# A change to a kernel

A Trainium2 kernel in raw Bass. Each change is traced through the code before it is run; then its result is given, and at the end why.

## The inputs

The reference program's inputs, by name, type and shape:

~~~text
L0_attn_x: float32 [4, 256, 256]
L0_attn_Wq: float32 [256, 256]
L0_attn_bq: float32 [256]
L0_attn_Wk: float32 [256, 256]
L0_attn_bk: float32 [256]
L0_attn_Wv: float32 [256, 256]
L0_attn_bv: float32 [256]
L0_attn_Wo: float32 [256, 256]
L0_attn_bo: float32 [256]
L0_ffn_router_weight: float32 [64, 256]
L0_ffn_gate_up_proj: float32 [64, 256, 192]
L0_ffn_down_proj: float32 [64, 96, 256]
L0_c: float32 [4, 256]
L0_wmod: float32 [256, 1536]
~~~

## The kernel

This version passes the check below. Parts that the changes do not touch are left out, as marked.

~~~python
import concourse.bass as bass
from concourse import mybir
from contextlib import ExitStack
def adaln_moe_program(nc, x, wqkvT, bias, woT, routerT, gate_up, down, cond, wmod,
                      rope, consts, token_ids, out):
    FP32, BF16, FP16 = mybir.dt.float32, mybir.dt.bfloat16, mybir.dt.float16
    I32, U32 = mybir.dt.int32, mybir.dt.uint32
    ACT, ALU, AX = mybir.ActivationFunctionType, mybir.AluOpType, mybir.AxisListType
    B, S, H = x.shape
    P = 128
    TPB = S // P
    HC = H // P
    NH = 16
    D = H // NH
    E, _, GU = gate_up.shape
    I = GU // 2
    K = 8
    CAP = 128
    TOK = B * S
    SLOTS = E * CAP
    ROW = H + 4
    NACC = 4
    ACCROWS = TOK + CAP
    EW = HC * (GU + 1) + H
    EARLY = 32
    GRP = 8
    SCALE = 1.0 / float(D) ** 0.5
    EPS = 1e-5
    FAR = -3.0e38
    BIGSLOT = 2 * SLOTS
    slot_rows = nc.dram_tensor("slot_rows", [SLOTS, ROW], FP32, kind="Internal").ap()
    sums = [nc.dram_tensor(f"sum{a}", [ACCROWS, H], FP32, kind="Internal").ap() for a in range(NACC)]
    LAST = GRP
    mod_dram = nc.dram_tensor("mod_rows", [B, 6 * H], FP32, kind="Internal").ap()
    ctx = ExitStack()
    with ctx:
        def sb(name, shape, dt=FP32):
            return ctx.enter_context(nc.sbuf_tensor(name, shape, dt))
        def sem(name):
            return ctx.enter_context(nc.semaphore(name))
        arena = sb("arena", [P, E * EW])
        x_sb = sb("x_sb", [P, B * TPB, H])
        gbB = sb("gbB", [P, B, H])
        rows = sb("rows", [P, TPB, ROW])
        cst = sb("cst", [P, 4 * P + NH + E])
        ident = cst[:, 0:P]
        tok = sb("tok", [P, B * TPB + 1], I32)
        router_sb = sb("router_sb", [P, HC, E])
        zero_row = sb("zero_row", [P, ROW])
        expert_w = arena[:, :].rearrange("p (e w) -> p e w", w=EW)
        NXE = 8
        stage = sb("stage", [P, NXE * (ROW + 1) + 2 * HC * CAP + 6 * I + 2 * CAP + NACC * H])
        def region(whole, at, limit):
            cur = [at]
            def take(shape, dt=FP32, parts=P):
                n = 1
                for d in shape:
                    n *= d
                w = n * (2 if dt in (BF16, FP16) else 4) // 4
                v = whole[0:parts, cur[0]:cur[0] + w]
                cur[0] += w
                assert cur[0] <= limit
                v = v if dt == FP32 else v.bitcast(dt)
                names = "abcde"[:len(shape)]
                if len(shape) == 1:
                    return v
                return v.rearrange("p (" + " ".join(names) + ") -> p " + " ".join(names), **dict(zip(names, shape)))
            return take
        ffn = region(stage, 0, stage.shape[1])
        xe = ffn([NXE, ROW])
        xeT = ffn([2, HC * CAP])
        tanhg = ffn([2, I])
        hid0 = ffn([2, I])
        hid = ffn([2, I])
        hidT = ffn([2, CAP], parts=I)
        gatew = ffn([NXE])
        ye = ffn([NACC, H])
        SC = TPB * S - P
        scratch = region(arena, EARLY * EW, E * EW)
        probT = scratch([2, 4 * SC])
        v_aug = scratch([TPB, NH, 32])
        qT = scratch([NH // 2, S], FP16)
        kT = scratch([NH // 2, S], FP16)
# ... lines 84 to 96 left out
        mod_sb = scratch([6 * H], parts=B)
        before = region(arena, EARLY * EW, EARLY * EW + 2 * 4 * SC)
        wmod_sb = before([HC, 6 * H])
        at = EARLY * EW + 2 * 4 * SC + TPB * NH * 32
        before = region(arena, at, at + NH * S)
        bias_p = before([3, P], BF16, parts=4 * H // P)
        at += NH * S // 2 + HC * S + TPB * H + (TPB + 1) * 2 * H + TPB * NH * 4 * D
        before = region(arena, at, at + 8 * H)
        bias_f = before([2, P], parts=4 * H // P)
        at += 2 * 512
        before = region(arena, at, at + 4 * H)
        mod_t = before([2, 2, H], parts=B)
        early = region(stage, 0, stage.shape[1])
        rope_sb = sb("rope_sb", [P, TPB, 2, D])
        ident16 = early([P], FP16)
        identb = early([P], BF16)
        maskb = early([P], BF16)
        maskTb = early([P], BF16)
        prefixb = early([P], BF16)
        onesb = early([P], BF16)
        pickb = early([NH, P], BF16)
        ones3 = early([P], BF16, parts=3)
        bias3 = early([4 * H], BF16, parts=3)
        condT = sb("condT", [P, 4, HC, B])
        modT = sb("modT", [P, 4, B])
        stats = sb("stats", [P, B * TPB, 6])
        mv1 = sb("mv1", [P, B * TPB, 2])
        rs1 = sb("rs1", [P, 4, B * TPB])
        mv2 = sb("mv2", [P, TPB, 2])
        rs2 = sb("rs2", [P, 4, TPB])
        rmax = sb("rmax", [P, TPB, NH])
        negr = early([TPB, NH])
        neg2 = early([TPB, 2, 4, NH], BF16)
        negT = early([S], BF16)
        rden = sb("rden", [P, TPB, NH])
        logit = early([TPB, E])
        logit_rep = early([TPB, E])
        top8 = sb("top8", [P, TPB, K])
        exp8 = sb("exp8", [P, TPB, K])
        sum8 = sb("sum8", [P, TPB])
        sel = early([TPB, E], BF16)
        seen = early([TPB + 1, E], BF16)
        code = early([2, TPB, E])
        code8 = sb("code8", [P, TPB, K])
        slot_idx = sb("slot_idx", [P, TPB, K], U32)
        bank = [ctx.enter_context(nc.psum_tensor(f"bank{i}", [P, 512], FP32)) for i in range(8)]
        bank16 = [b[:, :].bitcast(FP16) for b in bank]
# ... lines 144 to 149 left out
        s_w = sem("attn_weights_loaded")
        s_bias = sem("bias_loaded")
        s_b3 = sem("bias3_moved")
        s_md = sem("mod_stored")
        s_mb = sem("mod_broadcast")
        s_ew = sem("early_experts_loaded")
        s_lw = [sem(f"late_experts_loaded{n}") for n in range(2)]
        s_fill = sem("slots_filled")
        s_zero = sem("zero_row_ready")
        vch = sem("vector_chain")
        ach = sem("scalar_chain")
        gch = sem("gpsimd_chain")
        g_csts = sem("consts_converted")
# ... lines 163 to 204 left out
        a_h2T = sem("h2T_ready")
        p_log = sem("logits_in_bank")
        v_top = sem("top8_ready")
        a_sum = sem("sum8_ready")
        v_sel = sem("picks_ready")
        p_cum = sem("ranks_in_bank")
        v_rank = sem("ranks_bank_free")
        v_slot = sem("slots_ready")
        g_free = sem("rows_free")
        g_scat = sem("rows_scattered")
        g_rcol = sem("router_columns")
        xe_ld = [sem(f"slot_rows_loaded{j}") for j in range(NXE)]
        p_xeT = sem("xeT_in_bank")
        a_xeT = sem("xeT_ready")
        p_gu = sem("gate_up_in_bank")
        a_tg = sem("tanh_gate_ready")
        a_w = sem("gate_weight_ready")
        v_hid = sem("hidden_ready")
        p_hidT = sem("hiddenT_in_bank")
        a_hidT = sem("hiddenT_ready")
        p_ye = sem("expert_out_in_bank")
        v_ye = sem("expert_out_ready")
        added = [sem(f"added{a}") for a in range(NACC)]
        sum_ld = [[sem(f"sums_loaded{n}_{b}") for b in range(B)] for n in range(2)]
        v_out = sem("out_ready")
        s_out = sem("out_stored")
        groups = [[par + 8 * half + 2 * i for i in range(4)] for par in range(2) for half in range(2)]
        row0 = [64 * (g // 2) for g in range(4)]
        part = arena[:, 0:NACC * B * TPB * H].rearrange("p (n b a t h) -> p n b a t h", n=2, b=B, a=2, t=TPB)
        def sum_of(e):
            return e % NACC if e < E - LAST else e % 2
        def adds_before(e, a):
            return sum(1 for n in range(e) if sum_of(n) == a)
        ALL = range(TPB)
        def back_bank(what, alt):
            return bank[{"attT": (6, 3), "o": (7, 1), "h2T": (0, 2), "router": (7, 1)}[what][alt]]
        def tiles(ts):
            return slice(ts[0], ts[-1] + 1)
        def rope_part(t, n):
            return (rope1[:, t, n * H:(n + 1) * H].rearrange("p (h o d) -> p h o d", h=NH, o=1)
                    .broadcast_to([P, NH, 2, D]))
        block = ctx.enter_context(nc.Block())
        def linker(eng, chain):
            n = [0]
            def link(ins):
                n[0] += 1
                ins.then_inc(chain, 1)
                eng.wait_ge(chain, n[0])
            def clear():
                eng.sem_clear(chain)
                n[0] = 0
            return link, clear
        @block.sync
        def _(sp):
            wm = wmod.rearrange("(k p) n -> p k n", p=P)
            xr = x.rearrange("b (t p) h -> p (b t) h", p=P)
            sp.dma_start(condT[:, 0, :, :], cond).then_inc(s_ct, 16)
            sp.dma_start(bias_f[:, 0, :], bias).then_inc(s_bias, 16)
            sp.dma_start(x_sb[:, 0:TPB, :], xr[:, 0:TPB, :]).then_inc(s_x0, 16)
            sp.dma_start(wmod_sb[:, :, 0:2 * H], wm[:, :, 0:2 * H]).then_inc(s_m0, 16)
# ... lines 265 to 270 left out
            sp.dma_start(wo_sb, woT.rearrange("(k p) n -> p k n", p=P)).then_inc(s_w2, 16)
            sp.dma_start(router_sb[:, :, :], routerT.rearrange("(k p) n -> p k n", p=P)).then_inc(s_w2, 16)
            sp.wait_ge(g_bias, 1)
            for third in range(3):
                sp.dma_start(bias3[third:third + 1, :].rearrange("c (k n) -> c k n", n=P),
                             bias_p[:, third, :]).then_inc(s_b3, 16)
            def load_experts(e0, s):
                e1 = e0 + GRP
                for k in range(HC):
                    sp.dma_start(expert_w[:, e0:e1, k * (GU + 1):k * (GU + 1) + GU],
                                 gate_up[e0:e1, k * P:(k + 1) * P, :].rearrange("e p f -> p e f")).then_inc(s, 16)
                sp.dma_start(expert_w[0:I, e0:e1, HC * (GU + 1):EW],
                             down[e0:e1, :, :].rearrange("e i h -> i e h")).then_inc(s, 16)
            sp.wait_ge(s_zero, 1)
            def fill_slots(n):
                sp.dma_start(slot_rows[n * 1024:(n + 1) * 1024, :].rearrange("(e c) r -> c e r", c=CAP),
                             zero_row[:, None, :].broadcast_to([P, 8, ROW])).then_inc(s_fill, 16)
            for n in range(2):
                fill_slots(n)
            sp.wait_ge(v_mod, 1)
            sp.dma_start(mod_dram[:, 2 * H:], mod_sb[:, 2 * H:]).then_inc(s_md, 16)
            sp.wait_ge(s_md, 16)
            sp.dma_start(modB, mod_dram[None, :, 2 * H:5 * H].broadcast_to([P, B, 3 * H])).then_inc(s_mb, 16)
            sp.dma_start(gbB[:, :, :], mod_dram[None, :, 5 * H:6 * H].broadcast_to([P, B, H])).then_inc(s_mb, 16)
            for n in range(2, 8):
                fill_slots(n)
            for a in range(NACC):
                sp.dma_start(sums[a].rearrange("(n p) h -> p n h", p=P),
                             zero_row[:, None, 0:H].broadcast_to([P, ACCROWS // P, H])).then_inc(s_fill, 16)
            for e0 in range(0, EARLY, GRP):
                load_experts(e0, s_ew)
            def load_four(e):
                for k in range(HC):
                    sp.dma_start(expert_w[:, bass.ds(e, 4), k * (GU + 1):k * (GU + 1) + GU],
                                 gate_up[bass.ds(e, 4), k * P:(k + 1) * P, :].rearrange("e p f -> p e f")).then_inc(s_lw[1], 16)
                sp.dma_start(expert_w[0:I, bass.ds(e, 4), HC * (GU + 1):EW],
                             down[bass.ds(e, 4), :, :].rearrange("e i h -> i e h")).then_inc(s_lw[1], 16)
            sp.wait_ge(v_slot, B * TPB)
            late = list(range(EARLY, E, GRP))
            for e0 in late[:2]:
                load_experts(e0, s_lw[0])
            sp.wait_ge(g_scat, 16 * K * B * TPB)
            def load_slots(i, j, first):
                e = GRP * i + j
                if not first:
                    sp.wait_ge(added[j % NACC], 16 * (2 * i - 1 + j // NACC))
                sp.dma_start(xe[:, j, :], slot_rows.rearrange("(e c) r -> c e r", c=CAP)[:, e, :]).then_inc(xe_ld[j], 16)
            for j in range(GRP):
                load_slots(0, j, True)
            with sp.Fori(1, 3) as i:
                for j in range(GRP):
                    load_slots(i, j, False)
                    if j % 4 == 0:
                        load_four(i * GRP + j + E - EARLY // 2 - GRP)
            with sp.Fori(3, E // GRP) as i:
                for j in range(GRP):
                    load_slots(i, j, False)
            for pair in (1, 0):
                for a in (2 * pair, 2 * pair + 1):
                    sp.wait_ge(added[a], 16 * adds_before(E, a))
                for b in range(B):
                    for a in range(2):
                        sp.dma_start(part[:, pair, b, a, :, :],
                                     sums[2 * pair + a][b * S:(b + 1) * S, :].rearrange("(t p) h -> p t h", p=P)
                                     ).then_inc(sum_ld[pair][b], 16)
            for b in range(B):
                sp.wait_ge(v_out, b + 1)
                sp.dma_start(out[b].rearrange("(t p) h -> p t h", p=P), x_sb[:, bass.ts(b, TPB), :]).then_inc(s_out, 16)
            sp.wait_ge(s_out, 16 * B)
        @block.gpsimd
        def _(pool):
            link, clear = linker(pool, gch)
            nc.gpsimd.memset(ones3, 1.0)
            pool.wait_ge(s_bias, 16)
            link(nc.gpsimd.tensor_copy(bias_p[:, 0, :], bias_f[:, 0, :]))
            link(nc.gpsimd.tensor_tensor(bias_f[:, 1, :], bias_f[:, 0, :], bias_p[:, 0, :], ALU.subtract))
            link(nc.gpsimd.tensor_copy(bias_p[:, 1, :], bias_f[:, 1, :]))
            link(nc.gpsimd.tensor_tensor(bias_f[:, 0, :], bias_f[:, 1, :], bias_p[:, 1, :], ALU.subtract))
            nc.gpsimd.tensor_copy(bias_p[:, 2, :], bias_f[:, 0, :]).then_inc(g_bias, 1)
            link(nc.gpsimd.memset(zero_row[:, :], 0.0))
            pool.wait_ge(s_c, 48)
            nc.gpsimd.tensor_copy(zero_row[:, H + 2:H + 3].bitcast(I32), tok[:, B * TPB:B * TPB + 1]).then_inc(s_zero, 1)
            nc.gpsimd.memset(rows[:, :, H + 3:H + 4], 0.0).then_inc(g_free, 1)
            nc.gpsimd.tensor_copy(ident16, ident)
            nc.gpsimd.memset(v_aug, 0.0).then_inc(g_zv, 1)
            pool.wait_ge(g_zv, 1)
            nc.gpsimd.memset(v_aug[:, :, :, D:D + 1], 1.0)
            nc.gpsimd.tensor_copy(identb, ident)
            nc.gpsimd.tensor_copy(maskb, cst[:, P:2 * P]).then_inc(g_csts, 1)
            nc.gpsimd.tensor_copy(maskTb, cst[:, 2 * P:3 * P])
            nc.gpsimd.tensor_copy(prefixb, cst[:, 3 * P:4 * P])
            nc.gpsimd.memset(onesb, 1.0)
            nc.gpsimd.tensor_copy(pickb[:, :, :], cst[:, 4 * P:4 * P + NH, None].broadcast_to([P, NH, P])).then_inc(g_csts, 1)
            pool.wait_ge(s_w2, 32)
            def router_columns(e0, e1):
                for k in range(HC):
                    c = k * (GU + 1) + GU
                    nc.gpsimd.tensor_copy(expert_w[:, e0:e1, c:c + 1],
                                          router_sb[:, k, e0:e1].rearrange("p (e o) -> p e o", o=1)).then_inc(g_rcol, 1)
            router_columns(0, EARLY)
            pool.wait_ge(s_fill, 16 * (8 + NACC))
            def scatter(b):
                for t in range(TPB):
                    pool.wait_ge(v_slot, TPB * b + t + 1)
                    for k in range(K):
                        pool.indirect_dma_start(
                            slot_rows, bass.IndirectOffsetOnAxis(ap=slot_idx[:, t, k:k + 1], axis=0),
                            rows[:, t, :], None, bounds_check=SLOTS - 1, oob_is_err=False).then_inc(g_scat, 16)
            for b in range(B):
                scatter(b)
                pool.wait_ge(g_scat, 16 * K * (b + 1) * TPB)
                if b < B - 1:
                    nc.gpsimd.memset(rows[:, :, H + 3:H + 4], 0.0).then_inc(g_free, 1)
            router_columns(EARLY, E)
            def add_expert(e):
                a, j = sum_of(e), e % GRP
                pool.wait_ge(v_ye, e + 1)
                if adds_before(e, a):
                    pool.wait_ge(added[a], 16 * adds_before(e, a))
                pool.indirect_dma_start(
                    sums[a], bass.IndirectOffsetOnAxis(ap=xe[:, j, H + 2:H + 3].bitcast(U32), axis=0),
                    ye[:, j % NACC, :], None, bounds_check=ACCROWS - 1, oob_is_err=True,
                    compute_op=ALU.add).then_inc(added[a], 16)
            for e in range(E):
                add_expert(e)
        @block.scalar
        def _(act):
            link, clear = linker(act, ach)
            act.wait_ge(s_ct, 16)
            nc.scalar.activation(condT[:, 1, :, :], condT[:, 0, :, :], ACT.Tanh, scale=0.5).then_inc(a_tanh, 1)
            nc.scalar.preload_act_table_set("natural_log_exp_and_others")
            def rstd_guess(rs):
                link(nc.scalar.activation(rs[:, 1, :], rs[:, 0, :], ACT.Ln))
                return nc.scalar.activation(rs[:, 2, :], rs[:, 1, :], ACT.Exp, scale=-0.5)
            act.wait_ge(v_var1, 1)
            rstd_guess(rs1[:, :, 0:TPB]).then_inc(a_rs1, 1)
            act.wait_ge(v_modT, 1)
            def front(it):
                act.wait_ge(p_xnT, it + 1)
                for k in range(HC):
                    nc.scalar.activation(h1T[:, k, :], bank[3][:, k * S:(k + 1) * S], ACT.Identity,
                                         bias=modT[:, k, bass.ts(it, 1)], scale=modT[:, 2 + k, bass.ts(it, 1)]).then_inc(a_h1T, 1)
            def high(it, t):
                act.wait_ge(v_rope, TPB * it + t + 1)
                nc.scalar.activation(q_split[:, t, :, 0:2, :], rope_part(t, 0), ACT.Copy).then_inc(a_hi, 1)
                nc.scalar.activation(k_split[:, t, :, 0::2, :], rope_part(t, 1), ACT.Copy).then_inc(a_hi, 1)
            def softmax(b, it):
                n = 0
                for g in range(4):
                    if g >= 2:
                        act.wait_ge(p_pv, 4 * b + g - 1)
                    for part in range(3):
                        act.wait_ge(p_s2, 12 * b + n + 1)
                        dst = probT[:, g % 2, part * 512:(part + 1) * 512]
                        nc.scalar.activation(dst, bank[4 + n % 3][:, :], ACT.Exp, scale=SCALE).then_inc(a_exp, 1)
# ... lines 426 to 428 left out
                    if g >= 2:
                        half = g - 2
                        act.wait_ge(p_pv, 4 * b + 2 * half + 2)
                        nc.scalar.activation(att_sb[:, half, :], bank[7][:, :], ACT.Copy).then_inc(a_att, 1)
            def v_copy(it):
                act.wait_ge(p_qkv, TPB * (it + 1))
                nc.scalar.activation(v_aug[:, :, :, 0:D], bank[3][:, :].rearrange("p (t h d) -> p t h d", t=TPB, h=NH),
                                     ACT.Copy).then_inc(a_vaug, 1)
            def k_copy(it, t):
                act.wait_ge(p_qkT, 4 * it + 2 * t + 2)
                src = bank16[(0, 3)[t]].rearrange("p (g q) -> p g q", q=P)
                nc.scalar.activation(kT[:, :, t * P:(t + 1) * P], src, ACT.Copy).then_inc(a_kT, 1)
            def att_copy(ts, n, alt):
                act.wait_ge(p_attT, n)
                q = slice(ts[0] * P, (ts[-1] + 1) * P)
                nc.scalar.activation(attT[:, :, q], back_bank("attT", alt)[:, :].rearrange("p (k q) -> p k q", k=HC)[:, :, q],
                                     ACT.Copy).then_inc(a_attT, 1)
            def rstd(ts, n):
                act.wait_ge(v_x2, n)
                rstd_guess(rs2[:, :, tiles(ts)]).then_inc(a_rs2, 1)
            def h2_copy(ts, n, alt):
                act.wait_ge(p_h2T, n)
                q = slice(ts[0] * P, (ts[-1] + 1) * P)
                nc.scalar.activation(h2T[:, :, q], back_bank("h2T", alt)[:, :].rearrange("p (k q) -> p k q", k=HC)[:, :, q],
                                     ACT.Copy).then_inc(a_h2T, 1)
            def exp_sums(ts, n):
                act.wait_ge(v_top, n)
                for t in ts:
                    nc.scalar.activation(exp8[:, t, :], top8[:, t, :], ACT.Exp, bias=rows[:, t, H:H + 1],
                                         accum_out=sum8[:, t:t + 1]).then_inc(a_sum, 1)
            def negs(it):
                act.wait_ge(p_negT, it + 1)
                nc.scalar.activation(negT, bankb[0][:, 0:S], ACT.Copy).then_inc(a_negT, 1)
            front(0)
            act.wait_ge(v_var1, 2)
            rstd_guess(rs1[:, :, TPB:]).then_inc(a_rs1, 1)
            act.wait_ge(p_mod, 1)
            for n in range(1, 3):
                nc.scalar.activation(mod_sb[:, n * 512:(n + 1) * 512], bank[4 + n][0:B, :], ACT.Copy).then_inc(a_mod, 1)
            high(0, 0)
            high(0, 1)
            act.wait_ge(g_csts, 1)
            v_copy(0)
            k_copy(0, 0)
# ... lines 473 to 502 left out
            def expert_steps(i, j, first, last):
                s = GRP * i + j
                if not last:
                    act.wait_ge(p_xeT, s + 1)
                    if not (first and j < 2):
                        act.wait_ge(p_gu, s - 1)
                    nc.scalar.activation(xeT[:, j % 2, :], bank[j % 2][:, 0:HC * CAP], ACT.Copy).then_inc(a_xeT, 1)
                if not (first and j < 1) and not (last and j > 0):
                    q = (j - 1) % GRP
                    act.wait_ge(p_gu, s)
                    if not (first and j < 3):
                        act.wait_ge(v_hid, s - 2)
                    nc.scalar.activation(tanhg[:, q % 2, :], bank[2 + q % 2][:, 0:I], ACT.Tanh, scale=0.5).then_inc(a_tg, 1)
                    if not (first and j < GRP + 1):
                        act.wait_ge(v_ye, s - GRP)
                    nc.scalar.activation(gatew[:, q:q + 1], bank[2 + q % 2][:, GU:GU + 1], ACT.Exp,
                                         bias=xe[:, q, H:H + 1]).then_inc(a_w, 1)
                if not (first and j < 2) and not (last and j > 1):
                    q = (j - 2) % GRP
                    act.wait_ge(p_hidT, s - 1)
                    if not (first and j < 4):
                        act.wait_ge(p_ye, s - 3)
                    nc.scalar.activation(hidT[:, q % 2, :], bank[4 + q % 2][0:I, 0:CAP], ACT.Copy).then_inc(a_hidT, 1)
            for j in range(GRP):
                expert_steps(0, j, True, False)
            with act.Fori(1, E // GRP) as i:
                for j in range(GRP):
                    expert_steps(i, j, False, False)
            for j in range(3):
                expert_steps(E // GRP, j, False, True)
        @block.tensor
        def _(pe):
            mm = nc.tensor.matmul
            pe.wait_ge(v_silu, 1)
            pe.wait_ge(s_m0, 16)
            for n in range(4):
                for k in range(HC):
                    last = mm(bank[4][:, n * B:(n + 1) * B], wmod_sb[:, k, n * P:(n + 1) * P], condT[:, 3, k, :],
                              start=k == 0, stop=k == HC - 1)
            last.then_inc(p_modT, 1)
            pe.wait_ge(s_c, 48)
            def mod_rows():
                pe.wait_ge(s_m, 16)
                for n in range(1, 3):
                    for k in range(HC):
                        last = mm(bank[4 + n][0:B, :], condT[:, 3, k, :], wmod_sb[:, k, n * 512:(n + 1) * 512],
                                  start=k == 0, stop=k == HC - 1)
                last.then_inc(p_mod, 1)
            def front(it):
                pe.wait_ge(v_xn, it + 1)
                for t in range(TPB):
                    for k in range(HC):
                        last = nc.tensor.transpose(bank[3][:, k * S + t * P:k * S + (t + 1) * P],
                                                   xn[:, t, k * P:(k + 1) * P], ident)
                last.then_inc(p_xnT, 1)
            def qkv(it, t, what=(0, 1)):
                pe.wait_ge(a_h1T, HC * (it + 1))
                for n in what:
                    dst, c0, c1 = ((bank[1 + t][:, :], 0, 2 * H), (bank[3][:, t * H:(t + 1) * H], 2 * H, 3 * H))[n]
                    for k in range(HC):
                        mm(dst, h1T[:, k, t * P:(t + 1) * P], wqkv_sb[:, k, c0:c1], start=k == 0, stop=False)
                    last = mm(dst, ones3, bias3[:, c0:c1], start=False, stop=True)
                if 1 in what:
                    last.then_inc(p_qkv, 1)
# ... lines 567 to 575 left out
            def scores_for_max(it, n0, n1, b):
                if n0 == 0:
                    pe.wait_ge(v_qT, TPB * (it + 1))
                    pe.wait_ge(a_kT, TPB * (it + 1))
                for n in range(n0, n1):
                    g, part = n // 3, n % 3
                    r = slice(row0[g], row0[g] + 64)
                    heads, qt = ((groups[g], 0), (groups[g][0:2], 1), (groups[g][2:4], 1))[part]
                    bk = bank[4 + n % 3]
                    if n >= 3:
                        pe.wait_ge(v_max, 12 * it + n - 2)
                    elif b is None and n == 1:
                        pe.wait_ge(v_mod, 1)
                    w = (qt + 1) * P
                    view = bk[:, 0:len(heads) * w].rearrange("p (h k) -> p h k", k=w)
                    mm(view[:, :, w - P:w], identb, maskb[:, None, :].broadcast_to([P, len(heads), P]),
                       start=True, stop=False, skip_group_check=True)
                    for i, h in enumerate(heads):
                        last = mm(view[:, i, :], qT[r, h // 2, qt * P:(qt + 1) * P], kT[r, h // 2, 0:w],
                                  start=False, stop=i == len(heads) - 1, skip_group_check=True)
                    last.then_inc(p_s1, 1)
            def neg_transposes(it):
                pe.wait_ge(v_neg, it + 1)
                for t in range(TPB):
                    last = nc.tensor.transpose(bankb[0][:, t * P:(t + 1) * P],
                                               neg2[:, t, :, :, :].rearrange("p a c h -> p (a c h)"), identb)
                last.then_inc(p_negT, 1)
# ... lines 603 to 640 left out
            def att_transposes(b):
                pe.wait_ge(a_att, 2 * b + 2)
                for t in range(TPB):
                    for g in range(4):
                        last = nc.tensor.transpose(bank[4 + t][:, g * P:(g + 1) * P],
                                                   att_sb[:, g // 2, (g % 2) * S + t * P:(g % 2) * S + (t + 1) * P], ident)
                    last.then_inc(p_attq, 1)
# ... lines 648 to 661 left out
            def h2_transposes(ts, n, alt):
                pe.wait_ge(v_h2, n)
                for t in ts:
                    for k in range(HC):
                        last = nc.tensor.transpose(back_bank("h2T", alt)[:, k * S + t * P:k * S + (t + 1) * P],
                                                   rows[:, t, k * P:(k + 1) * P], ident)
                last.then_inc(p_h2T, 1)
            def router(ts, n, alt):
                pe.wait_ge(a_h2T, n)
                for t in ts:
                    for k in range(HC):
                        last = mm(back_bank("router", alt)[:, t * E:(t + 1) * E], h2T[:, k, t * P:(t + 1) * P],
                                  router_sb[:, k, :], start=k == 0, stop=k == HC - 1)
                last.then_inc(p_log, 1)
            def ranks(ts, n, alt):
                pe.wait_ge(v_sel, n)
                for t in ts:
                    dst = back_bank("router", alt)[:, 256 + t * E:256 + (t + 1) * E]
                    mm(dst, prefixb, sel[:, t, :], start=True, stop=False)
                    last = mm(dst, onesb, seen[:, t, :], start=False, stop=True)
                last.then_inc(p_cum, 1)
            def one_round(it, more):
# ... lines 684 to 686 left out
                att_transposes(b)
                split_transposes(it, 1)
                o_proj(b, ALL, it, 0)
                scores_for_max(it, 0, 3, b)
                if more:
                    front(it + 1)
                    qkv(it + 1, 0)
                scores_for_max(it, 3, 6, b)
                h2_transposes(ALL, it, 0)
                scores_for_max(it, 6, 9, b)
                router(ALL, it, 0)
                scores_for_max(it, 9, 10, b)
                if more:
                    qkv(it + 1, 1, (0,))
                scores_for_max(it, 10, 12, b)
                if more:
                    qkv(it + 1, 1, (1,))
                neg_transposes(it)
                ranks(ALL, it, 0)
            front(0)
            pe.wait_ge(s_w, 16)
            pe.wait_ge(s_b3, 48)
            qkv(0, 0)
            mod_rows()
            qkv(0, 1)
            pe.wait_ge(s_w2, 32)
            pe.wait_ge(g_csts, 1)
# ... lines 714 to 722 left out
            neg_transposes(0)
            with pe.Fori(1, B - 1) as it:
                one_round(it, True)
            one_round(B - 1, False)
            attend(B - 1)
            att_transposes(B - 1)
            for t in ALL:
                o_proj(B - 1, (t,), B + t, t)
            for t in ALL:
                h2_transposes((t,), B + t, t)
                router((t,), B + t, t)
            for t in ALL:
                ranks((t,), B + t, t)
            pe.wait_ge(v_slot, TPB * B)
            pe.wait_ge(g_rcol, HC)
            pe.wait_ge(s_ew, 16 * 3 * EARLY // GRP)
            def expert_steps(i, j, first, last_):
                s = GRP * i + j
                if not last_:
                    pe.wait_ge(xe_ld[j], 16 * i + 16)
                    if not (first and j < 2):
                        pe.wait_ge(a_xeT, s - 1)
                    for k in range(HC):
                        last = nc.tensor.transpose(bank[j % 2][:, k * CAP:(k + 1) * CAP], xe[:, j, k * P:(k + 1) * P], ident)
                    last.then_inc(p_xeT, 1)
                if not (first and j < 1) and not (last_ and j > 0):
                    q = (j - 1) % GRP
                    pe.wait_ge(a_xeT, s)
                    if not (first and j < 3):
                        pe.wait_ge(v_hid, s - 2)
                        pe.wait_ge(a_w, s - 2)
                    for k in range(HC):
                        last = mm(bank[2 + q % 2][:, 0:GU + 1], xeT[:, q % 2, k * CAP:(k + 1) * CAP],
                                  expert_w[:, s - 1, k * (GU + 1):(k + 1) * (GU + 1)], start=k == 0, stop=k == HC - 1)
                    last.then_inc(p_gu, 1)
                if not (first and j < 2) and not (last_ and j > 1):
                    q = (j - 2) % GRP
                    pe.wait_ge(v_hid, s - 1)
                    if not (first and j < 4):
                        pe.wait_ge(a_hidT, s - 3)
                    nc.tensor.transpose(bank[4 + q % 2][0:I, 0:CAP], hid[:, q % 2, :], ident).then_inc(p_hidT, 1)
                if not (first and j < 3):
                    q = (j - 3) % GRP
                    pe.wait_ge(a_hidT, s - 2)
                    if not (first and j < 5):
                        pe.wait_ge(v_ye, s - 4)
                    mm(bank[6 + q % 2][:, 0:H], hidT[:, q % 2, :], expert_w[0:I, s - 3, HC * (GU + 1):EW],
                       start=True, stop=True).then_inc(p_ye, 1)
            for j in range(GRP):
                expert_steps(0, j, True, False)
            with pe.Fori(1, EARLY // GRP) as i:
                for j in range(GRP):
                    expert_steps(i, j, False, False)
            pe.wait_ge(g_rcol, 2 * HC)
            half = (E - EARLY) // GRP // 2
            for n in range(2):
                pe.wait_ge(s_lw[n], 16 * 3 * half * (1, 2)[n])
                with pe.Fori(EARLY // GRP + n * half, EARLY // GRP + (n + 1) * half) as i:
                    for j in range(GRP):
                        expert_steps(i, j, False, False)
            for j in range(3):
                expert_steps(E // GRP, j, False, True)
        @block.vector
        def _(dve):
            link, clear = linker(dve, vch)
            V = nc.vector
            dve.wait_ge(a_tanh, 1)
            link(V.scalar_tensor_tensor(condT[:, 2, :, :], condT[:, 1, :, :], 1.0, condT[:, 0, :, :], ALU.add, ALU.mult))
            V.tensor_scalar(condT[:, 3, :, :], condT[:, 2, :, :], 0.5, None, ALU.mult).then_inc(v_silu, 1)
            def statistics(n0, n1):
                for n in range(n0, n1):
                    link(V.bn_stats(stats[:, n, :], x_sb[:, n, :]))
                for n in range(n0, n1):
                    link(V.bn_aggr(mv1[:, n, :], stats[:, n, :]))
                V.tensor_scalar(rs1[:, 0, n0:n1], mv1[:, n0:n1, 1], EPS, None, ALU.add).then_inc(v_var1, 1)
            def refine(rs):
                link(V.tensor_tensor(rs[:, 1, :], rs[:, 2, :], rs[:, 2, :], ALU.mult))
                link(V.tensor_tensor(rs[:, 1, :], rs[:, 1, :], rs[:, 0, :], ALU.mult))
                link(V.tensor_scalar(rs[:, 1, :], rs[:, 1, :], -0.5, 1.5, ALU.mult, ALU.add))
                link(V.tensor_tensor(rs[:, 3, :], rs[:, 1, :], rs[:, 2, :], ALU.mult))
# ... lines 803 to 810 left out
            def modulation_rows():
                dve.wait_ge(a_mod, 2)
                link(V.tensor_scalar(mod_sb[:, 4 * H:5 * H], mod_sb[:, 4 * H:5 * H], 1.0, None, ALU.add))
                g = mod_sb[:, 2 * H:].rearrange("p (n h) -> p n h", h=H)[:, 0::3, :]
                link(V.tensor_scalar(mod_t[:, 0, :, :], g, 0.0, 2.0, ALU.is_ge, ALU.mult))
                link(V.tensor_scalar(mod_t[:, 0, :, :], mod_t[:, 0, :, :], 1.0, None, ALU.subtract))
                link(V.scalar_tensor_tensor(mod_t[:, 1, :, :], g, -1.0, g, ALU.mult, ALU.max))
                V.scalar_tensor_tensor(g, mod_t[:, 1, :, :], 0.25, mod_t[:, 0, :, :], ALU.max, ALU.mult).then_inc(v_mod, 1)
# ... lines 819 to 842 left out
            def low(it, t):
                dve.wait_ge(a_hi, 2 * (TPB * it + t + 1))
                link(V.tensor_tensor(q_split[:, t, :, 2:4, :], rope_part(t, 0), q_split[:, t, :, 0:2, :], ALU.subtract))
                V.tensor_tensor(k_split[:, t, :, 1::2, :], rope_part(t, 1), k_split[:, t, :, 0::2, :],
                                ALU.subtract).then_inc(v_split, 1)
            def q_copy(it, t):
                dve.wait_ge(p_qkT, 4 * it + 2 * t + 1)
                src = bank16[(1, 2)[t]].rearrange("p (g q) -> p g q", q=P)
                V.tensor_copy(qT[:, :, t * P:(t + 1) * P], src).then_inc(v_qT, 1)
# ... lines 852 to 860 left out
            def split_maxima(it):
                dve.wait_ge(v_max, 12 * (it + 1))
                neg = negr[:, :, None, :].broadcast_to([P, TPB, 2, NH])
                link(V.tensor_scalar(negr[:, :, :], rmax[:, :, :], -1.0, None, ALU.mult))
                link(V.tensor_copy(neg2[:, :, :, 0, :], neg))
                V.tensor_tensor(neg2[:, :, :, 1, :], neg, neg2[:, :, :, 0, :], ALU.subtract).then_inc(v_neg, 1)
# ... lines 867 to 914 left out
            def slots(b, ts, n, alt):
                a = tiles(ts)
                dve.wait_ge(p_cum, n)
                rank = back_bank("router", alt)[:, 256:256 + TPB * E].rearrange("p (t e) -> p t e", t=TPB)[:, a, :]
                link(V.scalar_tensor_tensor(code[:, 0, a, :], rank, float(CAP), sel[:, a, :], ALU.is_le, ALU.mult))
                base = cst[:, None, 4 * P + NH:4 * P + NH + E].broadcast_to([P, len(ts), E])
                V.scalar_tensor_tensor(code[:, 1, a, :], rank, -1.0, base, ALU.mult, ALU.add).then_inc(v_rank, 1)
                dve.wait_ge(v_rank, n + 1)
                link(V.tensor_tensor(code[:, 0, a, :], code[:, 0, a, :], code[:, 1, a, :], ALU.mult))
                if len(ts) == TPB:
                    link(V.tensor_tensor(seen[:, 0, :], seen[:, TPB - 1, :], sel[:, TPB - 1, :], ALU.add))
                for t in ts:
                    link(V.max(code8[:, t, :], code[:, 0, t, :]))
                dve.wait_ge(a_sum, TPB * b + ts[-1] + 1)
                link(V.reciprocal(rows[:, a, H + 1], sum8[:, a]))
                link(V.tensor_copy(rows[:, a, H + 2:H + 3].bitcast(I32),
                                   tok[:, bass.ds(TPB * b + ts[0], len(ts))].rearrange("p (t o) -> p t o", o=1)))
                for t in ts:
                    V.tensor_scalar(slot_idx[:, t, :], code8[:, t, :], -1.0, float(BIGSLOT), ALU.mult, ALU.add).then_inc(v_slot, 1)
            def n_chain():
                return chain_count[0]
            chain_count = [0]
            plain_link, plain_clear = link, clear
            def link(ins):
                chain_count[0] += 1
                plain_link(ins)
            def clear():
                chain_count[0] = 0
                plain_clear()
            r2 = rope2.rearrange("p (t h) -> p t h", t=TPB)
            def mrow(b, n, ts):
                return modB[:, bass.ts(b, 1), n * H:(n + 1) * H].broadcast_to([P, len(ts), H])
# ... lines 947 to 965 left out
            def one_round(it, more):
# ... lines 967 to 983 left out
                slots(b, ALL, it, 0)
            with dve.Fori(1, B - 1) as it:
                clear()
                one_round(it, True)
            clear()
            one_round(B - 1, False)
            clear()
            attention_out(B - 1)
# ... lines 992 to 995 left out
            hidden_rows(B - 1, (1,), B + 1)
            slots(B - 1, (0,), B, 0)
            picks((1,), B + 1, 1)
            slots(B - 1, (1,), B + 1, 1)
            def expert_steps(i, j, first, last_):
                s = GRP * i + j
                if not (first and j < 1) and not (last_ and j > 0):
                    q = (j - 1) % GRP
                    gu = bank[2 + q % 2]
                    dve.wait_ge(a_w, s)
                    if not (first and j < 3):
                        dve.wait_ge(p_hidT, s - 2)
                    link(V.scalar_tensor_tensor(hid0[:, q % 2, :], tanhg[:, q % 2, :], 1.0, gu[:, 0:I], ALU.add, ALU.mult))
                    V.scalar_tensor_tensor(hid[:, q % 2, :], hid0[:, q % 2, :], 0.5, gu[:, I:GU],
                                           ALU.mult, ALU.mult).then_inc(v_hid, 1)
                if not (first and j < 3):
                    q = (j - 3) % GRP
                    dve.wait_ge(p_ye, s - 2)
                    dve.wait_ge(a_w, s - 2)
                    if not (first and j < 3 + NACC):
                        if isinstance(i, int) and GRP * i + j - 3 - NACC >= E - LAST:
                            before = GRP * i + j - 3 - NACC
                            dve.wait_ge(added[sum_of(before)], 16 * adds_before(before + 1, sum_of(before)))
                        else:
                            dve.wait_ge(added[q % NACC], 16 * (2 * i + (-1 if j < 3 else (j - 3) // NACC)))
                    V.tensor_scalar(ye[:, q % NACC, :], bank[6 + q % 2][:, 0:H], gatew[:, q:q + 1], xe[:, q, H + 1:H + 2],
                                    ALU.mult, ALU.mult).then_inc(v_ye, 1)
            clear()
            for j in range(GRP):
                expert_steps(0, j, True, False)
            with dve.Fori(1, E // GRP - 1) as i:
                clear()
                for j in range(GRP):
                    expert_steps(i, j, False, False)
            clear()
            def gated(b, pair):
                dve.wait_ge(sum_ld[pair][b], 32)
                ts = slice(TPB * b, TPB * b + TPB)
                s0, s1 = part[:, pair, b, 0, :, :], part[:, pair, b, 1, :, :]
                link(V.tensor_tensor(s0, s0, s1, ALU.add))
                link(V.tensor_tensor(s0, s0, gbB[:, b:b + 1, :].broadcast_to([P, TPB, H]), ALU.mult))
                return V.tensor_tensor(x_sb[:, ts, :], x_sb[:, ts, :], s0, ALU.add)
            for j in range(GRP):
                expert_steps(E // GRP - 1, j, False, False)
            link(gated(0, 1))
            for j in range(3):
# ... lines 1042 to 1046 left out
def kernel(**inputs):
# ... lines 1048 to 1052 left out
    B, S, H = a["attn_x"].shape
    D, P, E, CAP = 16, 128, a["ffn_router_weight"].shape[0], 128
    half = D // 2
# ... lines 1056 to 1086 left out
    args = [nc.dram_tensor(f"in_{n}", v.shape, mybir.dt.from_np(v.dtype), kind="ExternalInput").ap()
            for n, v in arrays.items()]
    args.append(nc.dram_tensor("out_y", (B, S, H), mybir.dt.float32, kind="ExternalOutput").ap())
# ... lines 1090 to 1093 left out
~~~

## The check

Each version is built for the chip and then run in the instruction-level simulator with its race detector on. The run must end, and the outputs must be finite and agree with the reference within bounds. A version can fail by a data race, a semaphore race, a deadlock, NaN or inf, wrong values, a read of memory that it has not written, or a refusal by the build. The simulator fills memory that was never written with NaN and refuses most reads of bytes that still belong to an earlier tile.

## Change 1, to the kernel above

~~~diff
--- before.py
+++ after.py
@@ -49,7 +49,7 @@
         zero_row = sb("zero_row", [P, ROW])
         expert_w = arena[:, :].rearrange("p (e w) -> p e w", w=EW)
         NXE = 8
-        stage = sb("stage", [P, NXE * (ROW + 1) + 2 * HC * CAP + 6 * I + 2 * CAP + NACC * H])
+        stage = sb("stage", [P, NXE * (ROW + 5) + 2 * HC * CAP + 6 * I + 2 * CAP + NACC * H])
         def region(whole, at, limit):
             cur = [at]
             def take(shape, dt=FP32, parts=P):
@@ -74,6 +74,7 @@
         hid = ffn([2, I])
         hidT = ffn([2, CAP], parts=I)
         gatew = ffn([NXE])
+        meta = ffn([NXE, 4])
         ye = ffn([NACC, H])
         SC = TPB * S - P
         scratch = region(arena, EARLY * EW, E * EW)
@@ -113,7 +114,7 @@
         maskb = early([P], BF16)
         maskTb = early([P], BF16)
         prefixb = early([P], BF16)
-        onesb = early([P], BF16)
+        onesb = sb("onesb", [P, P], BF16)[:, :]
         pickb = early([NH, P], BF16)
         ones3 = early([P], BF16, parts=3)
         bias3 = early([4 * H], BF16, parts=3)
@@ -153,7 +154,7 @@
         s_md = sem("mod_stored")
         s_mb = sem("mod_broadcast")
         s_ew = sem("early_experts_loaded")
-        s_lw = [sem(f"late_experts_loaded{n}") for n in range(2)]
+        s_lw = [sem(f"late_experts_loaded{n}") for n in range(3)]
         s_fill = sem("slots_filled")
         s_zero = sem("zero_row_ready")
         vch = sem("vector_chain")
@@ -208,12 +209,14 @@
         a_sum = sem("sum8_ready")
         v_sel = sem("picks_ready")
         p_cum = sem("ranks_in_bank")
+        v_ones = sem("ones_ready")
         v_rank = sem("ranks_bank_free")
         v_slot = sem("slots_ready")
         g_free = sem("rows_free")
         g_scat = sem("rows_scattered")
         g_rcol = sem("router_columns")
         xe_ld = [sem(f"slot_rows_loaded{j}") for j in range(NXE)]
+        v_meta = sem("meta_copied")
         p_xeT = sem("xeT_in_bank")
         a_xeT = sem("xeT_ready")
         p_gu = sem("gate_up_in_bank")
@@ -274,13 +277,13 @@
             for third in range(3):
                 sp.dma_start(bias3[third:third + 1, :].rearrange("c (k n) -> c k n", n=P),
                              bias_p[:, third, :]).then_inc(s_b3, 16)
-            def load_experts(e0, s):
-                e1 = e0 + GRP
+            def load_experts(e0, n, s):
+                some = bass.ds(e0, n)
                 for k in range(HC):
-                    sp.dma_start(expert_w[:, e0:e1, k * (GU + 1):k * (GU + 1) + GU],
-                                 gate_up[e0:e1, k * P:(k + 1) * P, :].rearrange("e p f -> p e f")).then_inc(s, 16)
-                sp.dma_start(expert_w[0:I, e0:e1, HC * (GU + 1):EW],
-                             down[e0:e1, :, :].rearrange("e i h -> i e h")).then_inc(s, 16)
+                    sp.dma_start(expert_w[:, some, k * (GU + 1):k * (GU + 1) + GU],
+                                 gate_up[some, k * P:(k + 1) * P, :].rearrange("e p f -> p e f")).then_inc(s, 16)
+                sp.dma_start(expert_w[0:I, some, HC * (GU + 1):EW],
+                             down[some, :, :].rearrange("e i h -> i e h")).then_inc(s, 16)
             sp.wait_ge(s_zero, 1)
             def fill_slots(n):
                 sp.dma_start(slot_rows[n * 1024:(n + 1) * 1024, :].rearrange("(e c) r -> c e r", c=CAP),
@@ -298,33 +301,29 @@
                 sp.dma_start(sums[a].rearrange("(n p) h -> p n h", p=P),
                              zero_row[:, None, 0:H].broadcast_to([P, ACCROWS // P, H])).then_inc(s_fill, 16)
             for e0 in range(0, EARLY, GRP):
-                load_experts(e0, s_ew)
-            def load_four(e):
-                for k in range(HC):
-                    sp.dma_start(expert_w[:, bass.ds(e, 4), k * (GU + 1):k * (GU + 1) + GU],
-                                 gate_up[bass.ds(e, 4), k * P:(k + 1) * P, :].rearrange("e p f -> p e f")).then_inc(s_lw[1], 16)
-                sp.dma_start(expert_w[0:I, bass.ds(e, 4), HC * (GU + 1):EW],
-                             down[bass.ds(e, 4), :, :].rearrange("e i h -> i e h")).then_inc(s_lw[1], 16)
+                load_experts(e0, GRP, s_ew)
             sp.wait_ge(v_slot, B * TPB)
-            late = list(range(EARLY, E, GRP))
-            for e0 in late[:2]:
-                load_experts(e0, s_lw[0])
+            load_experts(EARLY, GRP, s_lw[0])
+            load_experts(EARLY + GRP, GRP // 2, s_lw[0])
             sp.wait_ge(g_scat, 16 * K * B * TPB)
             def load_slots(i, j, first):
                 e = GRP * i + j
                 if not first:
-                    sp.wait_ge(added[j % NACC], 16 * (2 * i - 1 + j // NACC))
+                    sp.wait_ge(v_meta, e - GRP + 1)
+                    sp.wait_ge(p_xeT, e - GRP + 1)
                 sp.dma_start(xe[:, j, :], slot_rows.rearrange("(e c) r -> c e r", c=CAP)[:, e, :]).then_inc(xe_ld[j], 16)
             for j in range(GRP):
                 load_slots(0, j, True)
-            with sp.Fori(1, 3) as i:
+            def load_eight(i, s, weights):
                 for j in range(GRP):
                     load_slots(i, j, False)
-                    if j % 4 == 0:
-                        load_four(i * GRP + j + E - EARLY // 2 - GRP)
-            with sp.Fori(3, E // GRP) as i:
-                for j in range(GRP):
-                    load_slots(i, j, False)
+                    if weights and j % 4 == 0:
+                        load_experts(EARLY + GRP // 2 + 4 * i + j // 2, 2, s)
+            load_eight(1, s_lw[1], True)
+            with sp.Fori(2, 6) as i:
+                load_eight(i, s_lw[2], True)
+            with sp.Fori(6, E // GRP) as i:
+                load_eight(i, None, False)
             for pair in (1, 0):
                 for a in (2 * pair, 2 * pair + 1):
                     sp.wait_ge(added[a], 16 * adds_before(E, a))
@@ -359,7 +358,6 @@
             nc.gpsimd.tensor_copy(maskb, cst[:, P:2 * P]).then_inc(g_csts, 1)
             nc.gpsimd.tensor_copy(maskTb, cst[:, 2 * P:3 * P])
             nc.gpsimd.tensor_copy(prefixb, cst[:, 3 * P:4 * P])
-            nc.gpsimd.memset(onesb, 1.0)
             nc.gpsimd.tensor_copy(pickb[:, :, :], cst[:, 4 * P:4 * P + NH, None].broadcast_to([P, NH, P])).then_inc(g_csts, 1)
             pool.wait_ge(s_w2, 32)
             def router_columns(e0, e1):
@@ -388,7 +386,7 @@
                 if adds_before(e, a):
                     pool.wait_ge(added[a], 16 * adds_before(e, a))
                 pool.indirect_dma_start(
-                    sums[a], bass.IndirectOffsetOnAxis(ap=xe[:, j, H + 2:H + 3].bitcast(U32), axis=0),
+                    sums[a], bass.IndirectOffsetOnAxis(ap=meta[:, j, 2:3].bitcast(U32), axis=0),
                     ye[:, j % NACC, :], None, bounds_check=ACCROWS - 1, oob_is_err=True,
                     compute_op=ALU.add).then_inc(added[a], 16)
             for e in range(E):
@@ -510,13 +508,14 @@
                 if not (first and j < 1) and not (last and j > 0):
                     q = (j - 1) % GRP
                     act.wait_ge(p_gu, s)
+                    act.wait_ge(v_meta, s)
                     if not (first and j < 3):
                         act.wait_ge(v_hid, s - 2)
                     nc.scalar.activation(tanhg[:, q % 2, :], bank[2 + q % 2][:, 0:I], ACT.Tanh, scale=0.5).then_inc(a_tg, 1)
                     if not (first and j < GRP + 1):
                         act.wait_ge(v_ye, s - GRP)
                     nc.scalar.activation(gatew[:, q:q + 1], bank[2 + q % 2][:, GU:GU + 1], ACT.Exp,
-                                         bias=xe[:, q, H:H + 1]).then_inc(a_w, 1)
+                                         bias=meta[:, q, 0:1]).then_inc(a_w, 1)
                 if not (first and j < 2) and not (last and j > 1):
                     q = (j - 2) % GRP
                     act.wait_ge(p_hidT, s - 1)
@@ -533,6 +532,11 @@
         @block.tensor
         def _(pe):
             mm = nc.tensor.matmul
+            def keep_warm(n):
+                for _ in range(n):
+                    mm(bank[0][:, :], onesb, onesb[:, None, :].broadcast_to([P, 4, P]), start=True, stop=True)
+            pe.wait_ge(v_ones, 1)
+            keep_warm(13)
             pe.wait_ge(v_silu, 1)
             pe.wait_ge(s_m0, 16)
             for n in range(4):
@@ -540,6 +544,7 @@
                     last = mm(bank[4][:, n * B:(n + 1) * B], wmod_sb[:, k, n * P:(n + 1) * P], condT[:, 3, k, :],
                               start=k == 0, stop=k == HC - 1)
             last.then_inc(p_modT, 1)
+            keep_warm(6)
             pe.wait_ge(s_c, 48)
             def mod_rows():
                 pe.wait_ge(s_m, 16)
@@ -690,8 +695,10 @@
                 scores_for_max(it, 0, 3, b)
                 if more:
                     front(it + 1)
+                    keep_warm(3)
                     qkv(it + 1, 0)
                 scores_for_max(it, 3, 6, b)
+                keep_warm(4)
                 h2_transposes(ALL, it, 0)
                 scores_for_max(it, 6, 9, b)
                 router(ALL, it, 0)
@@ -704,6 +711,7 @@
                 neg_transposes(it)
                 ranks(ALL, it, 0)
             front(0)
+            keep_warm(10)
             pe.wait_ge(s_w, 16)
             pe.wait_ge(s_b3, 48)
             qkv(0, 0)
@@ -734,6 +742,8 @@
             for t in ALL:
                 ranks((t,), B + t, t)
             pe.wait_ge(v_slot, TPB * B)
+            pe.wait_ge(g_scat, 16 * K * B * TPB)
+            keep_warm(7)
             pe.wait_ge(g_rcol, HC)
             pe.wait_ge(s_ew, 16 * 3 * EARLY // GRP)
             def expert_steps(i, j, first, last_):
@@ -775,17 +785,22 @@
                     expert_steps(i, j, False, False)
             pe.wait_ge(g_rcol, 2 * HC)
             half = (E - EARLY) // GRP // 2
-            for n in range(2):
-                pe.wait_ge(s_lw[n], 16 * 3 * half * (1, 2)[n])
-                with pe.Fori(EARLY // GRP + n * half, EARLY // GRP + (n + 1) * half) as i:
-                    for j in range(GRP):
-                        expert_steps(i, j, False, False)
+            pe.wait_ge(s_lw[0], 16 * 3 * 2)
+            pe.wait_ge(s_lw[1], 16 * 3 * 2)
+            with pe.Fori(EARLY // GRP, EARLY // GRP + half) as i:
+                for j in range(GRP):
+                    expert_steps(i, j, False, False)
+            pe.wait_ge(s_lw[2], 16 * 3 * 2 * 4)
+            with pe.Fori(EARLY // GRP + half, E // GRP) as i:
+                for j in range(GRP):
+                    expert_steps(i, j, False, False)
             for j in range(3):
                 expert_steps(E // GRP, j, False, True)
         @block.vector
         def _(dve):
             link, clear = linker(dve, vch)
             V = nc.vector
+            V.memset(onesb, 1.0).then_inc(v_ones, 1)
             dve.wait_ge(a_tanh, 1)
             link(V.scalar_tensor_tensor(condT[:, 2, :, :], condT[:, 1, :, :], 1.0, condT[:, 0, :, :], ALU.add, ALU.mult))
             V.tensor_scalar(condT[:, 3, :, :], condT[:, 2, :, :], 0.5, None, ALU.mult).then_inc(v_silu, 1)
@@ -999,6 +1014,11 @@
             slots(B - 1, (1,), B + 1, 1)
             def expert_steps(i, j, first, last_):
                 s = GRP * i + j
+                if not last_:
+                    dve.wait_ge(xe_ld[j], 16 * i + 16)
+                    if not first:
+                        dve.wait_ge(added[j % NACC], 16 * (2 * i - 1 + j // NACC))
+                    V.tensor_copy(meta[:, j, 0:3], xe[:, j, H:H + 3]).then_inc(v_meta, 1)
                 if not (first and j < 1) and not (last_ and j > 0):
                     q = (j - 1) % GRP
                     gu = bank[2 + q % 2]
@@ -1018,7 +1038,7 @@
                             dve.wait_ge(added[sum_of(before)], 16 * adds_before(before + 1, sum_of(before)))
                         else:
                             dve.wait_ge(added[q % NACC], 16 * (2 * i + (-1 if j < 3 else (j - 3) // NACC)))
-                    V.tensor_scalar(ye[:, q % NACC, :], bank[6 + q % 2][:, 0:H], gatew[:, q:q + 1], xe[:, q, H + 1:H + 2],
+                    V.tensor_scalar(ye[:, q % NACC, :], bank[6 + q % 2][:, 0:H], gatew[:, q:q + 1], meta[:, q, 1:2],
                                     ALU.mult, ALU.mult).then_inc(v_ye, 1)
             clear()
             for j in range(GRP):
~~~

### Trace

1. The diff in order.
- `stage`: `ROW + 1` becomes `ROW + 5`; new `meta = ffn([NXE, 4])`.
- `onesb` leaves `early` for its own SBUF tensor.
- `s_lw` has three semaphores; `v_ones` and `v_meta` are new.
- `load_experts(e0, n, s)` takes a count; `load_four` goes.
- The late loads are split: 8 and 4 experts on `s_lw[0]`, then pairs inside `load_eight` on `s_lw[1]` and `s_lw[2]`.
- `load_slots` waits on `v_meta` and `p_xeT` instead of `added`.
- The Pool memset of `onesb` moves to the vector engine, with `v_ones`.
- The add's offsets, the gate bias and the `ye` scalar read `meta`.
- `keep_warm` adds matmuls into bank 0.
- PE gets a `g_scat` wait and new `s_lw` waits (96, 96, 384).
- DVE `expert_steps` copies `xe[:, j, H:H+3]` into `meta`.

2. Constants. `fill_slots` covers 8 × 1024 = 8192 slots = E × 128, so E = 64. In the old code `half` = (64-32)/8/2 = 2, and the wait of 16·3·2 on `s_lw[0]` matches two calls of 3 DMAs, so HC = 2. `load_four` at i=1 gave 48 and 52, at i=2 gave 56 and 60, which is consistent.

3. Space in `stage`. The size grows by 8 × 4 = 32 words, and `meta` takes 8 × 4 = 32 words. The limit assert in `take` still holds. `onesb` costs 256 bytes per partition; the growth is small.

4. `onesb` before its first read. DVE executes `V.memset(onesb, 1.0).then_inc(v_ones, 1)` first, and PE has `pe.wait_ge(v_ones, 1)` before `keep_warm(13)`. `ranks` comes later on PE. The Pool `g_csts` increments stay on `maskb` and `pickb`, so their count is still 2. Closed.

5. `keep_warm` and bank 0. Shape: stationary [128,128], moving [128,4,128], so 512 fp32 columns, one bank. Does any other engine read bank 0 then? In the round, `k_copy` reads `bank16[0]`, and `scores_for_max(it, 0, 3, b)` waits `a_kT` at `TPB * (it + 1)` before `keep_warm(3)`. The next `keep_warm(4)` sits directly before `h2_transposes`, which itself writes bank 0 at alt 0. At the tail, `h2T` in bank 0 was read by ACT before `a_h2T`, and PE waited on that in `router`. The waits for `negT`'s read of bank 0 are in left-out parts of `one_round`; no claim is made there. Nothing printed shows a conflict.

6. `meta` ordering. DVE waits `xe_ld[j]` ≥ 16i+16, copies, and increments `v_meta`. ACT needs the bias of expert s-1 and waits `v_meta` ≥ s, so expert s-1 is copied. Pool reads `meta[:, j, 2:3]` after `v_ye` ≥ e+1, and DVE made `ye` after the copy. DVE's own `meta[:, q, 1:2]` was copied three steps earlier, with waits and other DVE work between. ACT's `v_meta` wait precedes its `a_w` increment, and DVE waits `a_w`. Closed.

7. Overwrite of `meta[j]`. At i=1, j=0 DVE waits `added[0]` ≥ 16, the add of expert 0. At i=1, j=4: ≥ 32, experts 0 and 4. At i=7, j=7: `added[3]` ≥ 16·14, and expert 55 is the 14th of sum 3. The counts are right. ACT's read for s-8 ended before the `a_w` that DVE had waited for. No cycle: `ye` of s-8 is issued at step s-5.

8. Overwrite of `xe[j]`. Readers are now PE's transposes and DVE's copy. SP waits both to e-GRP+1, so at e=8 it needs count 1 of each, the steps of expert 0. Both readers had waited on `xe_ld[j]` before those increments, so the semaphore is not raised under a pending wait. Closed.

9. Which experts does the new loading name? `load_experts(32, 8, s_lw[0])` gives 32..39, and `load_experts(40, 4, s_lw[0])` gives 40..43. Then e0 = `EARLY + GRP // 2 + 4 * i + j // 2` = 36 + 4i + j//2, for j = 0 and 4, two each:
- i=1 (`s_lw[1]`): 40,41 and 42,43.
- i=2 (`s_lw[2]`): 44,45 and 46,47.
- i=3: 48..51.
- i=5, last trip: 56,57 and 58,59.
So 40..43 are loaded twice and 60..63 never. The totals still match: `s_lw[0]` 96, `s_lw[1]` 96, `s_lw[2]` 4·2·3·16 = 384. Nothing hangs, and no wait detects the shift.

10. Is the second write of 40..43 ordered after the first? The first posts on `s_lw[0]`, and only PE waits on that, at expert step 32. SP between them waits `g_scat`, `v_meta` and `p_xeT` for experts 0..4, none of which follows from `s_lw[0]`. Both are SP DMAs. The Trainium skill ("DMA: Bandwidth & Descriptors") states that completion is not FIFO per issuing engine and that data descriptors may finish writing out of order. Thus issue order alone does not order the two writes to the same columns of `expert_w`.

11. Does PE read 44..47 under a wait? After `s_lw[0]` ≥ 96 and `s_lw[1]` ≥ 96, `pe.Fori(4, 6)` runs s = 32..47. At i=5, j=5, s=45, the gate/up matmul reads `expert_w[:, 44, ...]`. That expert's DMAs post on `s_lw[2]`, whose wait `16 * 3 * 2 * 4` stands after this loop. The `xe_ld[j]` wait concerns a later SP DMA of other bytes. So the reads at s = 45..47 rest on the `xe_ld[j]` waits, not on `s_lw[2]`. `s_lw[1]` covers only 40..43, reloaded.

12. Experts 60..63. At s = 61..64 PE reads their columns 0:GU and the down rows. No DMA writes them, so they keep scratch contents or unwritten NaN. This is wrong or NaN data, met later than steps 10 and 11.

13. `g_rcol` columns at GU are written by Pool and are disjoint from 0:GU; the dynamic slices stay within 64. The added PE `g_scat` wait is reachable, since Pool's scatters need `v_slot` and `s_fill`, and nothing that PE does after that wait.

14. Weighing. The earliest suspect is the duplicate write of 40..43, with no wait on `s_lw[0]` between; next the PE read of 44..46, with no wait on `s_lw[2]`; last the missing 60..63. Should the first two be missing orders, they hold on every schedule and are what the race detector reports. The forecast is a data race; should the detector accept both, the missing experts would still give NaN or wrong values.

Verdict before the run: it fails with a data race (chance of passing: 2 in 100).

### Result

The version read memory that it had not written, or went out of bounds.

~~~text
RuntimeError: Attempt to read data for sbuf tensor arena (id: 6) accessed memory that's partially uninitialized
~~~

## Trying a fix

Steps 9 and 12 found it: `arena` is the tensor behind `expert_w`, and the base in `load_eight` is four experts low. The message names no expert; 60..63 fit. The base must start at 44 for i=1, which also removes the overlaps of steps 10 and 11.

~~~diff
--- before.py
+++ after.py
@@ -319,5 +319,5 @@
                     load_slots(i, j, False)
                     if weights and j % 4 == 0:
-                        load_experts(EARLY + GRP // 2 + 4 * i + j // 2, 2, s)
+                        load_experts(EARLY + GRP + 4 * i + j // 2, 2, s)
             load_eight(1, s_lw[1], True)
             with sp.Fori(2, 6) as i:
~~~

With base 40 + 4i + j//2, i=1 loads 44..47 on `s_lw[1]`, and i=2..5 load 48..63 on `s_lw[2]`. Each expert is loaded once, under the wait that precedes its read; the totals 96, 96 and 384 stay, and the last slice ends at 64. The remaining risk is a fault that the first one hid, in the `meta` ordering or in `keep_warm` against left-out readers of bank 0. A pass is likely. Chance of passing: 88 in 100.

The patched version passed the check.

The run passed with the start index moved, which confirms that index as the cause. It does not show which expert's bytes the refused read touched, and the patched version was not run on a chip. The patch cures the fault: one constant changes, no wait is added, and the split loads, `meta` and `keep_warm` all stay. Which bytes of 60..63 the scratch tiles had written before cannot be told from the print, since part of the scratch layout is left out.

## Why change 1 failed

The deciding rule comes from the code and the message: every expert's weights must be loaded before the matmul reads them, and a wait counts finished loads without knowing which experts they named. Before the change, `late[:2]` gave 32..47 and `load_four` gave 48..63, so each late expert had exactly one load under an awaited semaphore.

For 60..63, Pool's `router_columns(EARLY, E)` writes only column GU of each block, while the matmul reads the whole block, which fits "partially uninitialized".

A chip would be harmed: it would multiply leftover SBUF bytes for 60..63, since only the simulator marks unwritten memory (not run).

The trace in hindsight. Steps 9 and 12 found the cause; step 14 ranked it last. It said of the two supposed missing orders that they "are what the race detector reports", without setting the waits on the later `xe_ld` loads against those pairs; the run reported a read of unwritten bytes, so the forecast of a data race was wrong. Step 12 left the contents as "scratch contents or unwritten NaN" and never set the one Pool column against the whole-block read, which would have pointed to the refused read: no load writes those weights on any schedule. Step 12 also placed the reads wrongly: at s = 61..64 the matmul reads column GU too, and the down rows, indexed by `s - 3`, are read at s = 63..66.

The failing run reported neither pair. The patched version has neither pair: 40..43 are loaded once, and 44..47 post on `s_lw[1]`, awaited before `pe.Fori(EARLY // GRP, EARLY // GRP + half)`.

To carry over. When a change re-batches loads by a computed start index, list the indices of every call against those read: matching semaphore totals hide a doubled and a missing batch. Rank a read with no writer at all above one whose lack of an order is not shown.
